# A change to a kernel

A Trainium2 kernel in Tile. Each change is traced through the code before it is run; then its result is given, and at the end why.

## The inputs

From the reference program:

~~~python
kernel_name = 'mk_gps_d2_gnn_r16_9b443a'
~~~

The reference program's inputs, by name, type and shape:

~~~text
x: float32 [625, 1024]
src: int32 [10000]
dst: int32 [10000]
L0_gnn_rms_w: float32 [1024]
L0_gnn_W_down: float32 [1024, 256]
L0_gnn_Wl: float32 [256, 256]
L0_gnn_Wr: float32 [256, 256]
L0_gnn_att: float32 [4, 64]
L0_gnn_W_up: float32 [256, 1024]
L0_mix_W_q: float32 [1024, 1024]
L0_mix_b_q: float32 [1024]
L0_mix_W_k: float32 [1024, 1024]
L0_mix_b_k: float32 [1024]
L0_mix_W_v: float32 [1024, 1024]
L0_mix_b_v: float32 [1024]
L0_mix_W_o: float32 [1024, 1024]
L0_mix_b_o: float32 [1024]
L0_ffn_w_gate: float32 [256, 1024]
L0_ffn_w_up: float32 [256, 1024]
L0_ffn_w_down: float32 [1024, 256]
L1_gnn_W_self0: float32 [1024, 1024]
L1_gnn_W_neigh0: float32 [1024, 1024]
L1_gnn_b0: float32 [1024]
L1_gnn_W_self1: float32 [1024, 1024]
L1_gnn_W_neigh1: float32 [1024, 1024]
L1_gnn_b1: float32 [1024]
L1_mix_Wq: float32 [1024, 1024]
L1_mix_bq: float32 [1024]
L1_mix_Wk: float32 [1024, 1024]
L1_mix_bk: float32 [1024]
L1_mix_Wv: float32 [1024, 1024]
L1_mix_bv: float32 [1024]
L1_mix_Wo: float32 [1024, 1024]
L1_mix_bo: float32 [1024]
L1_ffn_g1: float32 [1024]
L1_ffn_g2: float32 [1024]
L1_ffn_Wq: float32 [1024, 1024]
L1_ffn_Wkc: float32 [256, 1024]
L1_ffn_Wvc: float32 [256, 1024]
L1_ffn_Wo: float32 [1024, 1024]
L1_ffn_Wr: float32 [8, 1024]
L1_ffn_expert_bias: float32 [8]
L1_ffn_sW1: float32 [1024, 1024]
L1_ffn_sW2: float32 [1024, 1024]
L1_ffn_sW3: float32 [1024, 1024]
L1_ffn_eW1: float32 [8, 1024, 1024]
L1_ffn_eW2: float32 [8, 1024, 1024]
L1_ffn_eW3: float32 [8, 1024, 1024]
~~~

## The kernel

This version passes the check below. Parts that the changes do not touch are left out, as marked.

~~~python
from contextlib import ExitStack
import concourse.bass as bass
import concourse.tile as tile
from concourse import mybir
from concourse.masks import make_identity
from concourse._compat import with_exitstack
FP = mybir.dt.float32
BF = mybir.dt.bfloat16
HF = mybir.dt.float16
FR = mybir.dt.float32r
I32 = mybir.dt.int32
AF = mybir.ActivationFunctionType
ALU = mybir.AluOpType
AX = mybir.AxisListType
PSUM = bass.MemoryType.PSUM
DRAM = bass.MemoryType.DRAM
N = 625
NT = 5
P = 125
NP = 626
HN = 313
E = 10000
ET = E // P
EN = -(-E // 128)
EF = E // 128
ER = E - EF * 128
# ... lines 27 to 34 stand in the diff
LEAST, MOST = 1.0e-22, 1.0e16
MAGIC = 12582912.0
BIG = 1.5 * 2.0**35
def gps_kernel(tc: tile.TileContext, w: dict, out: bass.AP):
    again = attempt(tc, w, out, False)
    with tc.If(again > 0):
        attempt(tc, w, out, True)
@with_exitstack
def attempt(ctx: ExitStack, tc: tile.TileContext, w: dict, out: bass.AP, shifted: bool):
    nc = tc.nc
    const = ctx.enter_context(tc.tile_pool(name="const", bufs=1))
    dram = ctx.enter_context(tc.tile_pool(name="dram", bufs=1, space=DRAM))
    psums = []
    def ps1(name):
        pool, n = psums[-1]
        return pool.tile([128, 512], FP, tag="ps1", name=name, bufs=n)
    def ps2(name):
        return psums[-1][0].tile([128, 2, 512], FP, tag="ps2", name=name, bufs=3)
    ident = const.tile([128, 128], FP, name="ident")
    make_identity(nc, ident)
# ... lines 55 to 66 left out
    def test(col, src, n, pool):
        p, f = src.shape
        lo = pool.tile([128, n], FP, tag="lo", name="lo", bufs=1)[0:p, 0:f]
        hi = pool.tile([128, n], FP, tag="hi", name="hi", bufs=1)[0:p, 0:f]
        nc.vector.tensor_scalar(lo, src, LEAST, None, op0=ALU.is_ge)
        nc.vector.tensor_scalar(hi, src, MOST, None, op0=ALU.is_le)
        nc.vector.tensor_tensor(lo, lo, hi, op=ALU.mult)
        nc.vector.tensor_reduce(inside[0:p, col:col + 1], lo, AX.X, ALU.min)
    turn = [0]
    def copy(dst, src):
        turn[0] ^= 1
        if turn[0]:
            nc.vector.tensor_copy(dst, src)
        else:
            nc.scalar.activation(dst, src, AF.Copy)
    def rows(pool, src, lo, n, tag, bufs=2):
        t = pool.tile([128, n], FP, tag=tag, name=tag, bufs=bufs)
        nc.sync.dma_start(out=t, in_=src[:, lo:lo + n].to_broadcast([128, n]))
        return t
    class Half:
        def __init__(self, pool, src, c, tag="w", padded=None, now=True):
            v = src.rearrange("(k p) n -> p k n", p=128)
            self.parts = []
            def load():
                i = len(self.parts)
                t = pool.tile([128, 4, 512], FP, tag=tag, name="w", padded_shape=padded)
                self.parts.append(t)
                return nc.sync.dma_start(out=t, in_=v[:, 4 * i:4 * i + 4, c * 512:(c + 1) * 512])
            self.load = lambda: behind(load(), latest["pe"])
            if now:
                load()
                load()
        def __call__(self, k, lo=0, n=512):
            return self.parts[k // 4][:, k % 4, lo:lo + n]
    def group(dst, pairs):
        for i, (lhsT, rhs) in enumerate(pairs):
            made = nc.tensor.matmul(dst, lhsT=lhsT, rhs=rhs, start=(i == 0), stop=(i == len(pairs) - 1))
        latest["pe"] = made.ins.name
    class Quarter:
        def __init__(self, lo, *parts, n=256):
            self.tiles = {}
            self.n = n
            self.source = {name: [(src, k, lo + 512 * (name[1] == "2")) for src, k in parts[int(name[0]) - 1]]
                           for name in ("11", "12", "21", "22")}
        def room(self, name):
            self.tiles[name] = wpool.tile([128, 2048 // self.n, self.n], FP, tag="w",
                                          name="wq" + name)
        def load(self, *names):
            for name in names:
                self.room(name)
                at = 0
                for src, k, lo in self.source[name]:
                    n = k.stop - k.start
                    nc.sync.dma_start(out=self.tiles[name][:, at:at + n, :],
                                      in_=w[src].rearrange("(k p) n -> p k n", p=128)[:, k, lo:lo + self.n])
                    at += n
        def mix(self, dst, a, b, op):
            nc.vector.tensor_tensor(self.tiles[dst], self.tiles[a], self.tiles[b], op=op)
        def third(self):
            self.mix("12", "22", "12", ALU.subtract)
        def second(self):
            self.mix("2", "12", "11", ALU.add)
        def first(self):
            self.mix("11", "22", "2", ALU.subtract)
        def fourth(self):
            self.mix("21", "21", "2", ALU.subtract)
    def add(dst, a, b):
        nc.vector.tensor_tensor(dst, a, b, op=ALU.add)
    latest = {}
    def behind(ins, name):
        tc.add_manual_dep(ins.ins, name, mybir.DependencyInfo(mybir.DependencyClass.Sync,
                                                              mybir.DependencyReason.DATA), reason="pace")
        return ins
    def feat(name, pairs):
        p = ps2(name)
        for h in range(2):
            group(p[:, h, :HN], [(a, b[:, h * HN:(h + 1) * HN]) for a, b in pairs])
        return p[:, :, :HN]
    def halves(ap):
        return ap.rearrange("p (h n) -> p h n", h=2)
    def nodes(t):
        return slice(t * P, (t + 1) * P)
    def pad(T):
        nc.vector.memset(T[:, :, N:NP], 0.0)
    def transpose_in(T, t, src, finish=None):
        for h in range(2):
            p = ps1("ptr").rearrange("p (c n) -> p c n", c=4)
            for c in range(4):
                k = 4 * h + c
                nc.tensor.transpose(p[:, c, :P], src[:, k * 128:(k + 1) * 128], ident[:P, :P])
            dst = T[:, 4 * h:4 * h + 4, nodes(t)]
            if finish is None:
                copy(dst, p[:, :, :P])
            else:
                finish(dst, p[:, :, :P], h)
    def rows_dma(eng, dst, src):
        return [eng.dma_start(out=dst[lo:hi], in_=src[lo:hi]) for lo, hi in ((0, 112), (112, P))]
# ... lines 164 to 185 left out
    wpool = graph.enter_context(tc.tile_pool(name="w", bufs=6))
    big = graph.enter_context(tc.tile_pool(name="big", bufs=2))
    midp = graph.enter_context(tc.tile_pool(name="mid", bufs=4))
# ... lines 189 to 191 left out
    hand.enter_context(tc.manual_schedule(engines={
        mybir.EngineType.PE, mybir.EngineType.DVE, mybir.EngineType.Activation,
        mybir.EngineType.Pool, mybir.EngineType.SP}))
    do = Stream()
    hold = {}
    def mid(shape, name):
        return midp.tile(shape, FP, tag="mid", name=name)
    def bigT(name):
        return big.tile([128, KC, NP], FP, tag="big", name=name, padded_shape=[128, KC, 640])
    class LinearAttention:
# ... lines 202 to 208 left out
        def bias(self, src, c, tag):
            t = mix.tile([128, 512], FP, tag=tag, name=tag, bufs=1)
            self.rows_on.dma_start(out=t, in_=src[:, c * 512:(c + 1) * 512].to_broadcast([128, 512]))
            return t
        def weights(self, c):
            self.wk, self.wv = (Half(wpool, w[self.names[i]], c) for i in (1, 3))
        def biases(self, c):
            self.bk, self.bv = (self.bias(w[self.names[i]], c, tag) for i, tag in ((2, "bk_t"), (4, "bv_t")))
        def half(self, c, loaded=False, biased=False):
# ... lines 218 to 221 left out
            self.kf = mid([P, NT, 512], "kf")
            self.v = mid([P, NT, 4, 129], "v")
            nc.gpsimd.memset(self.v[:, :, :, 128:129], 1.0)
            self.kv.append(mix.tile([128, 4, 256], FP, tag="kv", name="kv", bufs=2))
        def key(self, t):
            kf, bk, wk = self.kf, self.bk, self.wk
            def pe():
                hold["pk", t] = ps2("pk")[:, 0, :] if self.large else ps1("pk")
                group(hold["pk", t][:P], [(self.xnT[:, k, nodes(t)], wk(k)) for k in range(KC)])
# ... lines 231 to 242 left out
        def value(self, t):
            v, bv, wv = self.v, self.bv, self.wv
            def pe():
                hold["pv", t] = ps2("pv")[:, 0, :] if self.large else ps1("pv")
                group(hold["pv", t][:P], [(self.xnT[:, k, nodes(t)], wv(k)) for k in range(KC)])
# ... lines 248 to 253 left out
        def states(self):
            kf, v, kv = self.kf, self.v, self.kv[-1]
            raw = mix.tile([128, 4, 129], FP, tag="raw", name="raw", bufs=1)
            def state(a):
                def pe():
                    hold["pkv", a] = ps1("pkv")
                    group(hold["pkv", a][:, :129], [(kf[:, t, a * 128:(a + 1) * 128], v[:, t, a, :])
# ... lines 261 to 263 left out
                def after2():
                    mask = blockmask.unsqueeze(1).to_broadcast([128, 4, 128])
                    nc.vector.tensor_tensor(kv[:, :, 0:128], raw[:, :, 0:128], mask, op=ALU.mult)
                    nc.vector.tensor_tensor(kv[:, :, 128:256], raw[:, :, 128:129].to_broadcast([128, 4, 128]), mask,
# ... lines 268 to 300 left out
    with ExitStack() as st0:
# ... lines 302 to 306 left out
        with ExitStack() as edges:
            pool = edges.enter_context(tc.tile_pool(name="l0e", bufs=1))
            psA = edges.enter_context(ExitStack())
            psums.append((psA.enter_context(tc.tile_pool(name="psA", bufs=1, space=PSUM)), 3))
            xin = big.tile([P, NT, D], FP, tag="big", name="xin")
# ... lines 312 to 332 left out
            nc.gpsimd.iota(places, pattern=[[1, NP]], base=0, channel_multiplier=0,
                           allow_small_or_imprecise_dtypes=True)
# ... lines 335 to 347 left out
            at = pool.tile([128, EN], I32, name="at")
# ... lines 349 to 364 left out
            part = dict(done=0, held=0)
# ... lines 366 to 374 left out
            def count():
                if part["held"] or part["done"] == EN:
                    return False
                lo, hi, t = counting[part["done"]]
# ... lines 379 to 384 left out
                def pe():
                    od, os = hold["hot"]
                    if t == lo:
                        part["pc"] = psums[-1][0].tile([128, NT, 512], FP, tag="pct", name="pct", bufs=1)
                    for j in range(NT):
                        made = nc.tensor.matmul(part["pc"][:P, j, :HN], lhsT=os[:, nodes(j)],
# ... lines 391 to 484 left out
            ring = big.tile([128, 10, 940], BF, tag="big", name="ring", padded_shape=[128, 10, 1024])
# ... lines 486 to 503 left out
            def gather(g, j, side):
                lo, n, p = groups[g]
                if j == 0 and side == 0:
                    ab[g] = [pool.tile([128, G, 256], FP, tag=k, name=k, bufs=5) for k in ("ga", "gb")]
                if j < n:
                    src, ix = ((xl_d, si), (xr_d, di))[side]
                    got = nc.gpsimd.indirect_dma_start(
                        out=ab[g][side][0:p, j, :], out_offset=None, in_=src[:, :],
                        in_offset=bass.IndirectOffsetOnAxis(ap=ix[0:p, lo + j:lo + j + 1], axis=0))
                    if j == 0 and side == 0 and "pe" in latest:
                        behind(got, latest["pe"])
            def score_group(g):
                lo, n, p = groups[g]
# ... lines 517 to 521 left out
            def scatter(last):
                if chunks and chunks[0][0] <= min(last, beat["raised"] - 1):
                    g, j = chunks.pop(0)
                    lo, n, p = groups[g]
# ... lines 526 to 562 left out
            def raise_all(last):
                while beat["raised"] <= min(last, beat["scored"] - 1):
                    lo, n, p = groups[beat["raised"]]
# ... lines 566 to 625 left out
            def mixed(t, ks=range(KC), keep=None, then=None, paced=True, cs=(0, 1)):
                for c in cs:
                    def pe(c=c):
                        if c == 0 and ks[0] == 0:
                            hold["px", t] = ps2("px1")
                        for k in ks:
                            made = nc.tensor.matmul(hold["px", t][:P, c, :], lhsT=oT[:, k, nodes(t)], rhs=wo[c](k),
# ... lines 633 to 689 left out
            made = [gu[:, :, 0:256], gu[:, :, 256:512], dn]
# ... lines 691 to 959 left out
    sage = mixed_up.enter_context(tc.tile_pool(name="sage", bufs=1, reuse_waits="tile"))
# ... lines 961 to 964 left out
    def degrees():
# ... lines 966 to 968 left out
        if not shifted:
            most = sage.tile([128, 1], FP, name="most")
# ... lines 971 to 974 left out
            nc.vector.tensor_tensor(inside[:, 1:2], inside[:, 1:2], most, op=ALU.mult)
    def inverses():
        def on_partitions():
            own = mix.tile([P, NP], FP, tag="qe", name="own", bufs=1)[:, 0:N].rearrange("p (t n) -> p t n", t=NT)
            nc.vector.tensor_tensor(own, dinv[:P, 0:N].rearrange("p (t n) -> p t n", t=NT),
                                    ident[:P, :P].unsqueeze(1).to_broadcast([P, NT, P]), op=ALU.mult)
            nc.vector.tensor_reduce(dinvT, own, AX.X, ALU.add)
        return [lambda: nc.vector.reciprocal(dinv, dinv), on_partitions]
    def split(src, high, low):
        nc.scalar.activation(high, src, AF.Copy)
        if not shifted:
            nc.vector.tensor_tensor(low, src, high.bitcast(FP), op=ALU.subtract)
# ... lines 987 to 994 left out
    xnh = [[midp.tile([P, NT, 512], NUM, tag="mid", name="xnh") for i in range(2)]]
    def rows_of(c, t):
# ... lines 997 to 1000 left out
        nc.vector.tensor_scalar(xh, x[:, t, c * 512:(c + 1) * 512], mv1[:, t, 0:1],
                                rs1[:, t:t + 1], op0=ALU.subtract, op1=ALU.mult)
# ... lines 1003 to 1013 left out
    xnh.append([midp.tile([P, NT, 512], NUM, tag="mid", name="xnh"), sage.tile([P, NT, 512], NUM, name="xnl")])
# ... lines 1015 to 1020 left out
    every = slice(0, KC)
    front, back = slice(0, 4), slice(4, KC)
    quarters = [Quarter(256 * i, [(a, every)], [(b, every)]) for a, b in (("W_self0", "W_neigh0"), ("W_self1", "L1_Wo"))
                for i in range(2)] + [Quarter(0, [("W_neigh1", front)], [("W_neigh1", back)], n=512)]
    def seven_products(i, p1, p2, p6, p7, p4, p5, p3, between={}):
        now, then = quarters[i], quarters[i + 1] if i + 1 < len(quarters) else None
        def other(name):
# ... lines 1028 to 1034 left out
        other(1)
        p2()
        now.first()
        other(2)
        p6()
        now.fourth()
        other(6)
# ... lines 1042 to 1044 left out
        other(7)
# ... lines 1046 to 1048 left out
        other(4)
# ... lines 1050 to 1054 left out
        other(5)
# ... lines 1056 to 1060 left out
    for k in range(KC):
# ... lines 1062 to 1067 left out
        if k % 4 == 0:
            meanT.append(mid([128, 4, NP], "meanT"))
        def pe():
            p = hold["pa"] = ps2("pa")
            for h in range(2):
                group(p[:, h, 0:HN + 1], [(xp[:, s, k % 4 * 128:k % 4 * 128 + 128],
                                           CTr[:, s, h * (HN - 1):h * (HN - 1) + HN + 1])
                                          for xp in xnh[k // 4][:1 if shifted else 2] for s in range(NT)])
        def after(k=k):
            m = meanT[k // 4][:, k % 4, :]
            for h in range(2):
                nc.vector.tensor_tensor(m[:, h * HN:(h + 1) * HN], hold["pa"][:, h, h:h + HN],
                                        dinv[:, h * HN:(h + 1) * HN], op=ALU.mult)
# ... lines 1081 to 1085 left out
    hT = [mid([128, 4, NP], "hT") for i in range(2)]
    b_t = [spool.tile([128, D], FP, name=f"b_t{i}") for i in range(2)]
    for b, name in zip(b_t, ("b1", "L1_bo")):
        nc.gpsimd.dma_start(out=b, in_=w[name].to_broadcast([128, D]))
    S1, S2, S4 = (spool.tile([128, KC, HN], FP, name=f"S{i}") for i in (1, 2, 4))
    head, tail = slice(0, HN), slice(HN, NP)
    S3 = xnT1[:, :, tail]
    def four(f):
        for j in range(2):
            f(slice(4 * j, 4 * j + 4), meanT[j])
    def sum1(k, mean):
        nc.vector.tensor_tensor(S1[:, k, :], xnT1[:, k, tail], mean[:, :, tail], op=ALU.add)
    def sum2(k, mean):
        nc.vector.tensor_tensor(S2[:, k, :], S1[:, k, :], xnT1[:, k, head], op=ALU.subtract)
    def sum3(k, mean):
        nc.vector.tensor_tensor(S3[:, k, :], xnT1[:, k, head], xnT1[:, k, tail], op=ALU.subtract)
    def sum4(k, mean):
        nc.vector.tensor_tensor(S4[:, k, :], mean[:, :, head], S2[:, k, :], op=ALU.subtract)
# ... lines 1104 to 1106 left out
    def quarter(i):
        q = quarters[i]
        kept = {}
        u = spool.tile([128, 2, HN], FP, tag="u", name="u", bufs=2)
        u3 = spool.tile([128, 2, HN], FP, tag="u", name="u3", bufs=2)
        def product(name, right, after):
            def pe():
                kept[0] = ps2("pw")
                for a in range(2):
                    wt = q.tiles[name]
                    group(kept[0][:, a, :HN], [(wt[:, k, a * 128:(a + 1) * 128], right[k]) for k in range(KC)])
            return lambda: do(None, pe, lambda: after(kept[0][:, :, :HN]))
# ... lines 1119 to 1146 left out
    early, late4 = slice(0, 2 * P), slice(2 * P, 4 * P)
    S1, S2 = (mid([128, KC, 2 * P], name) for name in ("S1", "S2"))
    S3, S4 = (spool.tile([128, KC, 2 * P], FP, name=name) for name in ("S3", "S4"))
    def sub(dst, a, b):
        nc.vector.tensor_tensor(dst, a, b, op=ALU.subtract)
    def by_four(f):
        for j in range(2):
            k = slice(4 * j, 4 * j + 4)
            f(k, hT[j], oT[:, k, :])
    def on_tokens(name, left, wt, n, parts, after):
        def pe():
            p = hold[name] = ps2(name)
            for j in range(2):
                dst = p[:P, j, :] if n == 512 else p[:P, 0, 256 * j:256 * j + 256]
                group(dst, [(left(k)[:, j * P:(j + 1) * P], wt()[:, k, :]) for k in range(parts)])
# ... lines 1162 to 1165 left out
    def rows_quarter(i):
        q = quarters[2 + i]
        u, u3 = (spool.tile([P, 2, 256], FP, tag="u", name=name, bufs=2) for name in ("u", "u3"))
        def at(c, rows):
            return x[:, rows:rows + 2, c * 512 + 256 * i:c * 512 + 256 * i + 256]
        def plus(dst, *parts):
            for part in parts:
                add(dst, dst, part)
# ... lines 1174 to 1181 left out
        def p7(p):
            add(u3, p, u)
            plus(at(0, 2), u3)
        def p5(p):
            plus(at(1, 2), p, u3)
            add(u, p, u)
        return [product("11", h_(early), lambda p: nc.scalar.activation(u, p, AF.Copy)),
                product("21", o_(early), lambda p: plus(at(0, 0), p, u)),
                product("2", S_(S2), lambda p: add(u, p, u)),
                product("12", S_(S3), p7),
                product("21", o_(late4), lambda p: plus(at(0, 2), p)),
                product("11", S_(S1), p5),
                product("22", S_(S4), lambda p: plus(at(1, 0), p, u))]
# ... lines 1195 to 1202 left out
    rows_d = dram.tile([N + 1, D], FP, name="rows_d")
    y_d = dram.tile([128 * NB, D], FP, name="y_d")
    attn = ctx.enter_context(ExitStack())
    pool = attn.enter_context(tc.tile_pool(name="attn", bufs=1, reuse_waits="tile"))
    def by_gain(dst, src, which, h, n):
        g = g_t[:, which, 4 * h:4 * h + 4].unsqueeze(2).to_broadcast([128, 4, n])
        nc.vector.tensor_tensor(dst, src, g, op=ALU.mult)
    g_t = few.tile([128, 2, KC], FP, name="g_t")
    nc.gpsimd.dma_start(out=g_t[:, 0, :], in_=w["g1"])
    nc.gpsimd.dma_start(out=g_t[:, 1, :], in_=w["g2"])
    zero = pool.tile([128, 256], FP, name="zero")
# ... lines 1214 to 1222 stand in the diff
    rs2 = few.tile([P, NT], FP, name="rs2")
    r1 = few.tile([P, NT], FP, name="r1")
    r2 = few.tile([P, NT], FP, name="r2")
    def norm_rows(t):
        st = pool.tile([P, 2, 6], FP, tag="st", name="st", bufs=2)
        for h in range(2):
            nc.vector.bn_stats(st[:, h, :], x[:, t, h * 512:(h + 1) * 512])
        nc.vector.bn_aggr(mv2[:, t, :], st)
        rs, rr = rs2[:, t:t + 1], r1[:, t:t + 1]
        nc.scalar.activation(rs, mv2[:, t, 1:2], AF.Sqrt, bias=eps_ln[:P], scale=1.0)
# ... lines 1233 to 1237 left out
        xs = hold["xs", t] = pool.tile([P, D], FP, tag="xs", name="xs", bufs=2)
        nc.vector.tensor_scalar(xs, x[:, t, :], mv2[:, t, 0:1], rr, op0=ALU.subtract, op1=ALU.mult)
    def turn_rows(T, t, which):
        xs = hold.pop(("xs", t))
        do(None, lambda: transpose_in(T, t, xs, lambda dst, src, h: by_gain(dst, src, which, h, P)))
    oT4 = pool.tile([128, KC, P], FP, name="oT4")
    nc.scalar.activation(oT4, oT[:, :, nodes(4)], AF.Copy)
    z = [big.tile([P, 2, NT, 512], NUM, tag="big", name="z") for c in range(2)]
    S12, S34 = (mid([128, 2, 4, 2 * P], name) for name in ("S12", "S34"))
    S1, S2, S3, S4 = (S[:, i] for S in (S12, S34) for i in range(2))
    wn1 = quarters[4]
    def z_last(c):
        def pe():
            hold["pz"] = ps1("pz")
            group(hold["pz"][:P], [(hT[k // 4][:, k % 4, nodes(4)], wn1.tiles[f"{1 + k // 4}{1 + c}"][:, k % 4, :])
                                   for k in range(KC)])
        do(None, pe, lambda: split(hold["pz"][:P], z[c][:, 0, 4, :], z[c][:, 1, 4, :]))
    def z_products():
        u, u3 = (pool.tile([P, D], FP, tag="xs", name=name, bufs=2).rearrange("p (j n) -> p j n", j=2)
# ... lines 1257 to 1273 left out
    def of_neighbours(t):
        def pe():
            p = hold["px"] = ps2("px3")
            for c in range(2):
                group(p[:P, c, :], [(CTr[:, s, nodes(t)], z[c][:, i, s, :]) for i in range(1 if shifted else 2)
# ... lines 1279 to 1283 left out
    def last_tile(c):
        ws, wo = (Half(wpool, w[name], c) for name in ("W_self1", "L1_Wo"))
        def now():
            def pe():
                hold["pr"] = ps2("pr")[:, 0, :]
                group(hold["pr"][:P], [(hT[k // 4][:, k % 4, nodes(4)], ws(k)) for k in range(KC)]
# ... lines 1290 to 1327 left out
    kvc = mid([128, 2 * NP + NT * 256], "kvc")
    kcT = kvc[:, 0:2 * NP].rearrange("p (a n) -> p a n", a=2)
    vc = kvc[:P, 2 * NP:].rearrange("p (t e) -> p t e", t=NT)
    wkc = wpool.tile([128, KC, 256], FP, tag="w", name="wkc")
    nc.sync.dma_start(out=wkc, in_=w["Wkc"].rearrange("(k p) n -> p k n", p=128))
    wvc = wpool.tile([128, KC, 256], FP, tag="w", name="wvc")
    nc.sync.dma_start(out=wvc, in_=w["Wvc"].rearrange("(k p) n -> p k n", p=128))
    wq = [Half(wpool, w["Wq"], c) for c in range(2)]
    def value(t):
        def pe():
            hold["pv"] = ps1("pvc")
            group(hold["pv"][:P, :256], [(nxT[:, k, nodes(t)], wvc[:, k, :]) for k in range(KC)])
        do(None, pe, lambda: copy(vc[:, t, :], hold["pv"][:P, :256]))
    def in_halves(name, pairs, dst):
        def piece(h):
            def pe():
                if h == 0:
                    hold[name] = ps2(name)
                group(hold[name][:, h, :HN], [(a, b[:, h * HN:(h + 1) * HN]) for a, b in pairs])
            do(None, pe, (lambda: copy(halves(dst), hold[name][:, :, :HN])) if h else None)
        return piece
    def query(head, a):
        dst = qT[head % 2][:, a, :]
# ... lines 1351 to 1353 left out
    for i in range(2):
        qT.append(mid([128, 2, NP], "qT"))
# ... lines 1356 to 1376 left out
    def shifted_attention():
        pT = big.tile([128, NT, D], FP, tag="big", name="pT")[:P, :, 0:NP]
        nc.gpsimd.memset(pT[:, :, N:NP], 0.0)
        def score(head, t):
            q = qT[head % 2]
            def pe():
                psc = hold["psc", t] = ps2("psc")
                for h in range(2):
                    group(psc[:P, h, :HN], [(q[:, a, nodes(t)], kcT[:, a, h * HN:(h + 1) * HN]) for a in range(2)])
            def after():
                psc = hold.pop(("psc", t))[:P, :, :HN]
# ... lines 1388 to 1394 left out
            def after2():
                pr, den = hold["pr", t]
                nc.vector.tensor_tensor(den, den, pr[:, N:NP], op=ALU.subtract)
# ... lines 1398 to 1400 left out
        def turn_scores(t):
            def pe():
                pr, _ = hold.pop(("pr", t))
                pp = hold["pp"] = [ps1("ppT").rearrange("p (c n) -> p c n", c=4) for i in range(2)]
                for s in range(NT):
                    nc.tensor.transpose(pp[s // 4][:P, s % 4, :P], pr[:, nodes(s)], ident[:P, :P])
# ... lines 1407 to 1411 left out
        def attend(head, a):
            def pe():
                hold["po", a] = feat("po", [(vc[:, s, a * 128:(a + 1) * 128], pT[:, s, :]) for s in range(NT)])
            do(None, pe, lambda: copy(halves(aT[:, 2 * head + a, :]), hold["po", a]))
        for head in range(4):
# ... lines 1417 to 1420 left out
                attend(head - 1, 0)
                attend(head - 1, 1)
            turn_scores(0)
            score(head, 2)
            turn_scores(1)
            score(head, 3)
            ahead[0](0)
            ahead[0](1)
            turn_scores(2)
            score(head, 4)
            turn_scores(3)
# ... lines 1432 to 1437 stand in the diff
        ring = big.tile([128, 8, 640], FP, tag="big", name="ring")
        recs = pool.tile([128, NP], FP, tag="pr", name="recs", bufs=3)
        nc.gpsimd.memset(recs, 1.0)
        def pT(head, s):
            return ring[:P, (NT * head + s) % 8, 0:NP]
        def score(head, s):
            q = qT[head % 2]
            def pe():
                psc = hold["psc", s] = ps2("psc")
                for h in range(2):
                    group(psc[:P, h, :HN], [(kcT[:, a, nodes(s)], q[:, a, h * HN:(h + 1) * HN]) for a in range(2)])
            def after():
                p = pT(head, s)
                nc.vector.tensor_scalar(halves(p), hold.pop(("psc", s))[:P, :, :HN], 16.0 * LIMIT, None, op0=ALU.min)
                nc.scalar.activation(p, p, AF.Exp, scale=1.0 / 16.0)
            def after2():
                if s == 1:
                    hold["den", head] = pool.tile([P, NP], FP, tag="xs", name="den", bufs=2, padded_shape=[P, D])
# ... lines 1456 to 1473 left out
        for head in range(4):
            ahead = [query(head + 1, a) for a in range(2)] if head < 3 else [lambda h: None] * 2
            score(head, 0)
            if head:
                denominators(head - 1)
            score(head, 1)
            if head:
                attend(head - 1, 0)
            score(head, 2)
            if head:
                attend(head - 1, 1)
# ... lines 1485 to 1493 stand in the diff
        attend(3, 1)
        for a in range(2):
            divide(3, a)
        c = pool.tile([128, NP], FP, tag="pr", name="c", bufs=3)
        nc.vector.tensor_scalar(c, recs, 1.0 / MOST, 1.0 / LEAST, op0=ALU.max, op1=ALU.min)
        nc.vector.tensor_tensor(c, c, recs, op=ALU.is_equal)
        nc.vector.tensor_reduce(inside[:, 2:3], c, AX.X, ALU.min)
    (shifted_attention if shifted else attention)()
    wo = [Half(wpool, w["Wo"], c) for c in range(2)]
    front, back = slice(0, 4), slice(4, KC)
# ... lines 1504 to 1509 left out
    wr = pool.tile([128, KC, NE], FP, name="wr")
    nc.gpsimd.dma_start(out=wr, in_=w["Wr"].rearrange("(k p) n -> p k n", p=128))
    xsum = {}
    def project(t):
        def prep():
            xs = hold["X", t] = pool.tile([128, D], FP, tag="yb", name="X", bufs=2)[:P]
            nc.vector.tensor_scalar(xs, x[:, t, :], mv2[:, t, 0:1], rs2[:, t:t + 1],
                                    op0=ALU.subtract, op1=ALU.mult)
        def pe():
            hold["pX", t] = ps2("pX2")
            for c in range(2):
                group(hold["pX", t][:P, c, :], [(aT[:, k, nodes(t)], wo[c](k)) for k in range(KC)])
        def after():
# ... lines 1523 to 1525 left out
            xs = hold["xs", t] = pool.tile([128, D], FP, tag="xg", name="xs", bufs=2)[:P]
            rr = r2[:, t:t + 1]
            nc.scalar.activation(xs, X, AF.Square, accum_out=rr)
            nc.scalar.activation(rr, rr, AF.Sqrt, bias=eps_6[:P], scale=1.0 / D)
# ... lines 1530 to 1541 left out
    S12, S34 = (mid([128, 2, 4, HN], name) for name in ("S12", "S34"))
    S1, S2, S3, S4 = (S[:, i] for S in (S12, S34) for i in range(2))
    def eighth(i):
        q = quarters[i]
        uu = mid([128, 4, 2, HN], "uu")
        kept = {}
        def product(name, right, after):
            def of(j):
                def pe():
                    kept[j] = ps2("ph13")
                    for a in range(2):
                        group(kept[j][:, a, :HN], [(q.tiles[name][:, 4 * j + k, a * 128:(a + 1) * 128], right[:, k, :])
                                                   for k in range(4)])
                do(None, pe, lambda: after(j, kept[j][:, :, :HN], uu[:, j], uu[:, 2 + j]))
            def both():
                of(0)
                of(1)
            return both
        def done(j, c, h, a, b):
            dst = hT[:, 4 * c + 2 * i:4 * c + 2 * i + 2, h]
            got = pool.tile([128, 2, HN], FP, tag="su", name="got", bufs=2)
            if j == 0:
                add(dst, a, b)
                nc.scalar.activation(got, dst, AF.Sigmoid)
                kept["gate"] = got
            else:
                add(got, a, b)
                for part in (kept["gate"], got):
                    nc.vector.tensor_tensor(dst, dst, part, op=ALU.mult)
# ... lines 1571 to 1587 left out
    nc.vector.tensor_tensor(S2, S1, tT[:, front, head], op=ALU.subtract)
# ... lines 1589 to 1593 left out
    nc.vector.tensor_tensor(S3, tT[:, front, head], tT[:, front, tail], op=ALU.subtract)
    eb_t = pool.tile([P, NE], FP, name="eb_t")
    nc.gpsimd.dma_start(out=eb_t, in_=w["expert_bias"].to_broadcast([P, NE]))
    lg = pool.tile([P, NT, NE], FP, name="lg")
    lgT = pool.tile([NE, NP], FP, name="lgT")
    def logits():
        hold["plT"] = ps2("plgT")
        for h in range(2):
            group(hold["plT"][:NE, h, :HN], [(wr[:, k, :], tT[:, k, h * HN:(h + 1) * HN]) for k in range(KC)])
    def turn_logits():
        pl = hold["pl"] = ps1("plg")
        for t in range(NT):
            nc.tensor.transpose(pl[:P, t * NE:(t + 1) * NE], lgT[:, nodes(t)], ident[:NE, :NE])
    num = pool.tile([P, NT, NE], FP, name="num")
    nc.gpsimd.iota(num, pattern=[[0, NT], [1, NE]], base=-99, channel_multiplier=0,
                   allow_small_or_imprecise_dtypes=True)
    before = pool.tile([P, P], FP, name="before")
# ... lines 1611 to 1619 stand in the diff
    token = pool.tile([P, 2, NT], HF, name="token")
    nc.gpsimd.iota(token, pattern=[[0, 2], [P, NT]], base=-N, channel_multiplier=1,
                   allow_small_or_imprecise_dtypes=True)
    place = pool.tile([128, 2, NT], I32, name="place")
    nc.gpsimd.memset(place, 0)
    do(None, logits, lambda: nc.vector.tensor_copy(halves(lgT), hold["plT"][:NE, :, :HN]))
    p6_()
    now.fourth()
    then.load("11")
    do(None, turn_logits)
    nc.vector.tensor_tensor(lg, hold["pl"][:P, 0:NT * NE].rearrange("p (t e) -> p t e", t=NT),
                            eb_t.unsqueeze(1).to_broadcast([P, NT, NE]), op=ALU.add)
    def wide(v):
        return v.unsqueeze(2).to_broadcast([P, NT, NE])
# ... lines 1634 to 1637 left out
    nc.vector.tensor_tensor(lg, lg, wide(m0), op=ALU.subtract)
# ... lines 1639 to 1643 left out
    for i in range(2):
        m = small(f"best{i}")
        nc.vector.tensor_reduce(m, lg, AX.X, ALU.max)
        hot = pool.tile([P, NT, NE], FP, name=f"hot{i}")
# ... lines 1648 to 1657 left out
    nc.vector.tensor_tensor(e2, best[1], best[0], op=ALU.subtract)
# ... lines 1659 to 1662 left out
    both = pool.tile([P, NT, NE], FP, name="both")
    nc.vector.tensor_tensor(both, hots[0], hots[1], op=ALU.add)
    flat = both.rearrange("p t e -> p (t e)")
    nc.vector.tensor_tensor(S4, tT[:, back, head], S2, op=ALU.subtract)
    p7_()
    then.load("22")
    def ranks():
        hold["prt"] = ps1("prt")
        group(hold["prt"][:P, 0:NT * NE], [(before, flat)])
        group(hold["prt"][:P, NT * NE:2 * NT * NE], [(ones[:P, :P], flat)])
        group(hold["prt"][:P, 2 * NT * NE:2 * NT * NE + 4], [(ones[:, :P], inside)])
    do(None, ranks)
    ptot = hold["prt"][:, NT * NE:2 * NT * NE]
    rank = pool.tile([P, NT + 1, NE], FP, name="rank")
    nc.vector.tensor_copy(rank[:, 0:NT, :], hold["prt"][:P, 0:NT * NE].rearrange("p (t e) -> p t e", t=NT))
    upto = pool.tile([P, NT + 1, NE], FP, name="upto")
    nc.vector.memset(upto[:, 0, :], 0.0)
    for t in range(NT):
        nc.vector.tensor_tensor(upto[:, t + 1, :], upto[:, t, :], ptot[:P, t * NE:(t + 1) * NE], op=ALU.add)
# ... lines 1682 to 1699 stand in the diff
        nc.vector.tensor_reduce(place_f[:, i, :], hots[i], AX.X, ALU.add)
    nc.vector.tensor_copy(place[:P], place_f)
    at = pool.tile([P, 2, 2 * NT], I32, name="at")
    flat = place[:P].rearrange("p i t -> p (i t)")
    nc.vector.tensor_scalar(at[:, 0, :], flat, 127, None, op0=ALU.bitwise_and)
    nc.vector.tensor_scalar(at[:, 1, :], flat, 7, None, op0=ALU.arith_shift_right)
    at_h = pool.tile([P, 2, 2 * NT], HF, name="at_h")
    nc.vector.tensor_copy(at_h, at)
    in_slot = pool.tile([P, 2 * NT, 128], HF, tag="xg", name="in_slot", bufs=2,
                        padded_shape=[P, 2 * NT + 6, 128])
    nc.vector.tensor_tensor(in_slot, count_up.unsqueeze(1).to_broadcast([P, 2 * NT, 128]),
                            at_h[:, 0, :].unsqueeze(2).to_broadcast([P, 2 * NT, 128]), op=ALU.is_equal)
    in_blk = pool.tile([P, 2 * NT, NB], HF, name="in_blk")
    nc.vector.tensor_tensor(in_blk, count_up[:, 0:NB].unsqueeze(1).to_broadcast([P, 2 * NT, NB]),
                            at_h[:, 1, :].unsqueeze(2).to_broadcast([P, 2 * NT, NB]), op=ALU.is_equal)
# ... lines 1715 to 1729 stand in the diff
        hold["psl"] = ps1("psl")
        group(hold["psl"][:, 0:NB], [(in_slot[:, i, :], in_blk[:, i, :]) for i in range(2 * NT)])
    do(None, tokens, lambda: nc.vector.tensor_scalar(slots, hold["psl"][:, 0:NB], float(N), None, op0=ALU.add))
    p5_()
    then.third()
    p3_()
    then.room("2")
    p1_, p2_, p6_, p7_, p4_, p5_, p3_ = eighth(1)
    p1_()
    then.second()
    p2_()
    then.first()
    p6_()
    then.fourth()
    p7_()
    p4_()
    p5_()
# ... lines 1747 to 1766 stand in the diff
            pu = ps2("pu")
            group(pu[:, 0, :], [(xgT[:, k, :], w1(k)) for k in range(KC)])
            group(pu[:, 1, :], [(xgT[:, k, :], w3(k)) for k in range(KC)])
            su = pool.tile([128, 512], FP, tag="su", name="su", bufs=2, padded_shape=[128, 2 * HN])
            nc.scalar.activation(su, pu[:, 0, :], AF.Sigmoid)
            nc.vector.tensor_tensor(su, pu[:, 0, :], su, op=ALU.mult)
            nc.vector.tensor_tensor(su, pu[:, 1, :], su, op=ALU.mult)
            p = ps1("phb").rearrange("p (c n) -> p c n", c=4)
            for a in range(4):
                nc.tensor.transpose(p[:, a, :], su[:, a * 128:(a + 1) * 128], ident)
            copy(hb[:, 4 * c:4 * c + 4, :], p)
        yb = pool.tile([128, D], FP, tag="yb", name="yb", bufs=2)
        py = ps2("pyb")
        for c in range(2):
            w2 = Half(midp, W2, c, tag="mid", padded=[128, 4, 645])
# ... lines 1782 to 1807 stand in the diff
            pair = []
            for i, (tag, n) in enumerate((("xg", 2), ("yb", 2))):
                yg = pool.tile([128, D], FP, tag=tag, name="yg", bufs=n)
                nc.gpsimd.indirect_dma_start(out=yg, out_offset=None, in_=y_d[:, :],
                                             in_offset=bass.IndirectOffsetOnAxis(ap=place[:, i, t:t + 1], axis=0))
                pair.append(yg)
            return pair
        def shared(t):
            for c in range(2):
                pp = ps1("py")
                group(pp[:P], [(hT[:, k, nodes(t)], sw2[k // 5][:, k % 5, c * 512:(c + 1) * 512])
# ... lines 1819 to 1836 left out
    return again
# ... lines 1838 to 1895 left out
def kernel(**inputs):
# ... lines 1897 to 1901 left out
    for name, a in _layout({k: np.asarray(v) for k, v in inputs.items()}).items():
        a = np.ascontiguousarray(a)
        arrays[f"in_{name}_dram"] = a
        args[name] = nc.dram_tensor(f"in_{name}_dram", a.shape, mybir.dt.from_np(a.dtype),
                                    kind="ExternalInput").ap()
    out = nc.dram_tensor("out_0_dram", (N, D), FP, kind="ExternalOutput").ap()
# ... lines 1908 to 1911 left out
~~~

## The check

Each version is built for the chip and then run in the instruction-level simulator with its race detector on. The run must end, and the outputs must be finite and agree with the reference within bounds. A version can fail by a data race, a semaphore race, a deadlock, NaN or inf, wrong values, a read of memory that it has not written, or a refusal by the build. The simulator fills memory that was never written with NaN and refuses most reads of bytes that still belong to an earlier tile. Tile gives a tile its slot at its first write; tiles of one tag take their slots in the order in which the code first writes them, while other ready work may be reordered; a deadlock over slots is found when the kernel is built. The race detector takes semaphore waits and drains, with what follows from them, as order. Queue order serves between TensorE's matmuls and transposes, except in the row-tile case below; on another engine it does not order a compute instruction's write after an earlier compute instruction's read, whatever the distance. It also counts as data races, when nothing orders them, two engines on one PSUM bank and 32-partition quadrant, reads included; two matmuls from different row tiles of one tiling mode into one bank and quadrant; and two Pool instructions in which different Q7 cores both read or both write the same 16 partitions, the cores being counted from each operand's start partition. A wait on an engine's compute instruction covers its earlier compute instructions. Most reads of SBUF or PSUM bytes last written under another tensor's name are refused, padding included.

## Change 1, to the kernel above

~~~diff
--- before.py
+++ after.py
@@ -27,8 +27,10 @@
 D = 1024
 KC = D // 128
 NE = 8
-NB = 17
-NB_MIN = 10
+NS = 20
+NW = 8
+NB = NS + 2 * NW
+WIDE = 192
 FAR = -1.0e30
 LIMIT = 60.0
 LINEAR = 20.0
@@ -1214,9 +1216,11 @@
     nc.gpsimd.memset(zero, 0.0)
     for k in range(4):
         nc.gpsimd.dma_start(out=rows_d[N:N + 1, k * 256:(k + 1) * 256], in_=zero[0:1, :])
-    for b in range(NB_MIN, NB):
-        nc.gpsimd.dma_start(out=y_d[b * 128:(b + 1) * 128, :].rearrange("p (a n) -> p a n", a=4),
-                            in_=zero.unsqueeze(1).to_broadcast([128, 4, 256]))
+    blank = y_d.rearrange("(p r) (a n) -> p r a n", p=128, a=4)
+    def clear(*parts):
+        for r in parts:
+            behind(nc.gpsimd.dma_start(out=blank[:, 4 * r:4 * r + 4].rearrange("p r a n -> p (r a) n"),
+                                       in_=zero.unsqueeze(1).to_broadcast([128, 16, 256])), latest["pe"])
     nxT = pool.tile([128, KC, NP], FP, name="nxT")
     nc.gpsimd.memset(nxT[:, :, N:NP], 0.0)
     mv2 = few.tile([P, NT, 2], FP, name="mv2")
@@ -1432,6 +1436,8 @@
             ahead[1](0)
             ahead[1](1)
             turn_scores(4)
+            clear(2 * head, 2 * head + 1)
+        clear(8)
         attend(3, 0)
         attend(3, 1)
     def attention():
@@ -1485,9 +1491,12 @@
             score(head, 3)
             ahead[0](0)
             ahead[0](1)
+            clear(2 * head)
             score(head, 4)
             ahead[1](0)
             ahead[1](1)
+            clear(2 * head + 1)
+        clear(8)
         do()
         attend(3, 0)
         denominators(3)
@@ -1611,9 +1620,11 @@
     nc.gpsimd.memset(before, 1.0)
     nc.gpsimd.affine_select(out=before, in_=before, pattern=[[1, P]], compare_op=ALU.is_gt, fill=0.0,
                             base=0, channel_multiplier=-1)
-    blk = pool.tile([P, NB, NE], FP, name="blk")
-    nc.gpsimd.iota(blk, pattern=[[1, NB], [0, NE]], base=0, channel_multiplier=0,
-                   allow_small_or_imprecise_dtypes=True)
+    blk = pool.tile([P, NS + NW, NE], FP, name="blk")
+    jobs = (slice(0, NS), slice(NS, NS + NW))
+    for job in jobs:
+        nc.gpsimd.iota(blk[:, job, :], pattern=[[1, job.stop - job.start], [0, NE]], base=0, channel_multiplier=0,
+                       allow_small_or_imprecise_dtypes=True)
     count_up = pool.tile([P, 128], HF, name="count_up")
     nc.gpsimd.iota(count_up, pattern=[[1, 128]], base=0, channel_multiplier=0,
                    allow_small_or_imprecise_dtypes=True)
@@ -1682,18 +1693,44 @@
     nblk = pool.tile([P, NE], I32, name="nblk")
     nc.vector.tensor_scalar(nblk, upto[:, NT, :], 127.0, None, op0=ALU.add)
     nc.vector.tensor_scalar(nblk, nblk, 7, None, op0=ALU.arith_shift_right)
-    ends = [pool.tile([P, NE], FP, name=f"ends{i}") for i in range(4)]
-    nc.vector.tensor_copy(ends[0], nblk)
-    first_blk = pool.tile([P, NE], FP, name="first_blk")
+    blocks = pool.tile([P, NE], FP, name="blocks")
+    nc.vector.tensor_copy(blocks, nblk)
+    ends = [pool.tile([P, 2, NE], FP, name=f"ends{i}") for i in range(4)]
+    single, wide_ = ends[0][:, 0, :], ends[0][:, 1, :]
+    nc.vector.scalar_tensor_tensor(wide_, blocks, -128.0, upto[:, NT, :], op0=ALU.mult, op1=ALU.add)
+    nc.vector.tensor_scalar(wide_, wide_, float(WIDE - 256), None, op0=ALU.is_le)
+    nc.vector.scalar_tensor_tensor(wide_, blocks, 2.0, wide_, op0=ALU.is_ge, op1=ALU.mult)
+    nc.vector.scalar_tensor_tensor(single, wide_, -2.0, blocks, op0=ALU.mult, op1=ALU.add)
     for i in range(3):
         d = 1 << i
-        nc.vector.tensor_copy(ends[i + 1][:, 0:d], ends[i][:, 0:d])
-        nc.vector.tensor_tensor(ends[i + 1][:, d:NE], ends[i][:, d:NE], ends[i][:, 0:NE - d], op=ALU.add)
+        nc.vector.tensor_copy(ends[i + 1][:, :, 0:d], ends[i][:, :, 0:d])
+        nc.vector.tensor_tensor(ends[i + 1][:, :, d:NE], ends[i][:, :, d:NE], ends[i][:, :, 0:NE - d], op=ALU.add)
+    first_blk = pool.tile([P, 2, NE], FP, name="first_blk")
     nc.vector.tensor_tensor(first_blk, ends[3], ends[0], op=ALU.subtract)
-    nc.vector.tensor_scalar(first_blk, first_blk, 128.0, None, op0=ALU.mult)
+    meta = pool.tile([P, NS + NW + 4], I32, name="meta")
+    counts = meta[:, NS + NW:NS + NW + 4]
+    nc.vector.tensor_copy(counts[:, 0:2], ends[3][:, :, NE - 1])
+    nc.vector.tensor_scalar(counts[:, 2:3], counts[:, 0:1], 2, None, op0=ALU.arith_shift_right)
+    nc.vector.tensor_scalar(counts[:, 0:1], counts[:, 0:1], 3, None, op0=ALU.bitwise_and)
+    shift = pool.tile([P, 1], FP, name="shift")
+    nc.vector.tensor_scalar(shift, counts[:, 0:1], -1.0, 4.0, op0=ALU.mult, op1=ALU.add)
+    nc.vector.tensor_scalar(first_blk[:, 0, :], first_blk[:, 0, :], shift, None, op0=ALU.add)
+    nc.vector.tensor_scalar(ends[3][:, 0, :], ends[3][:, 0, :], shift, None, op0=ALU.add)
+    other = pool.tile([P, NE], FP, name="other")
+    nc.vector.tensor_scalar(other, first_blk[:, 1, :], 2.0, float(NS + 2), op0=ALU.mult, op1=ALU.add)
+    nc.vector.tensor_tensor(other, other, blocks, op=ALU.subtract)
+    nc.vector.tensor_tensor(other, other, first_blk[:, 0, :], op=ALU.subtract)
+    for v in (other, single, first_blk[:, 0, :]):
+        nc.vector.tensor_scalar(v, v, 128.0, None, op0=ALU.mult)
+    def per_expert(v):
+        return v.unsqueeze(1).to_broadcast([P, NT, NE])
     rank = rank[:, 0:NT, :]
     nc.vector.tensor_tensor(rank, rank, upto[:, 0:NT, :], op=ALU.add)
-    nc.vector.tensor_tensor(rank, rank, first_blk.unsqueeze(1).to_broadcast([P, NT, NE]), op=ALU.add)
+    in_wide = pool.tile([P, NT, NE], FP, name="in_wide")
+    nc.vector.tensor_tensor(in_wide, rank, per_expert(single), op=ALU.is_ge)
+    nc.vector.tensor_tensor(in_wide, in_wide, per_expert(other), op=ALU.mult)
+    nc.vector.tensor_tensor(rank, rank, per_expert(first_blk[:, 0, :]), op=ALU.add)
+    nc.vector.tensor_tensor(rank, rank, in_wide, op=ALU.add)
     place_f = pool.tile([P, 2, NT], FP, name="place_f")
     for i in range(2):
         nc.vector.tensor_tensor(hots[i], hots[i], rank, op=ALU.mult)
@@ -1715,15 +1752,15 @@
     nc.vector.tensor_tensor(in_blk, in_blk, token.rearrange("p i t -> p (i t)").unsqueeze(2)
                             .to_broadcast([P, 2 * NT, NB]), op=ALU.mult)
     slots = pool.tile([128, NB], I32, name="slots")
-    nc.vector.tensor_tensor(blk, blk, ends[3].unsqueeze(1).to_broadcast([P, NB, NE]), op=ALU.is_ge)
-    exp_f = pool.tile([P, NB], FP, name="exp_f")
+    for i, job in enumerate(jobs):
+        nc.vector.tensor_tensor(blk[:, job, :], blk[:, job, :],
+                                ends[3][:, i:i + 1, :].to_broadcast([P, job.stop - job.start, NE]), op=ALU.is_ge)
+    exp_f = pool.tile([P, NS + NW], FP, name="exp_f")
     nc.vector.tensor_reduce(exp_f, blk, AX.X, ALU.add)
-    meta = pool.tile([P, NB + 2], I32, name="meta")
     within = pool.tile([P, 1], FP, name="within")
     nc.vector.tensor_reduce(within, hold["prt"][:P, 2 * NT * NE:2 * NT * NE + 4], AX.X, ALU.add)
-    nc.vector.tensor_scalar(meta[:, NB + 1:NB + 2], within, -1.0, 512.0, op0=ALU.mult, op1=ALU.add)
-    nc.vector.tensor_scalar(meta[:, 0:NB], exp_f, float(NE - 1), None, op0=ALU.min)
-    nc.vector.tensor_copy(meta[:, NB:NB + 1], ends[3][:, NE - 1:NE])
+    nc.vector.tensor_scalar(counts[:, 3:4], within, -1.0, 512.0, op0=ALU.mult, op1=ALU.add)
+    nc.vector.tensor_scalar(meta[:, 0:NS + NW], exp_f, float(NE - 1), None, op0=ALU.min)
     p4_()
     then.load("21")
     def tokens():
@@ -1747,20 +1784,28 @@
     p3_()
     do.flush()
     hand.close()
-    def block(b):
-        e = nc.values_load(meta[0:1, b:b + 1], engines=(mybir.EngineType.SP,), min_val=0, max_val=NE - 1,
+    def expert(i):
+        e = nc.values_load(meta[0:1, i:i + 1], engines=(mybir.EngineType.SP,), min_val=0, max_val=NE - 1,
                            skip_runtime_bounds_check_because="clamped to the experts' range on the chip")
-        W1, W3, W2 = (w["e" + k][bass.ds(e, 1)].rearrange("o a b -> (o a) b") for k in ("W1", "W3", "W2"))
-        xg = pool.tile([128, D], FP, tag="xg", name="xg", bufs=2)
+        return [w["e" + k][bass.ds(e, 1)].rearrange("o a b -> (o a) b") for k in ("W1", "W3", "W2")]
+    def take(b, n=128):
+        xg = pool.tile([128, D], FP, tag="xg", name="xg", bufs=2)[:n]
         nc.gpsimd.indirect_dma_start(out=xg, out_offset=None, in_=rows_d[:, :],
-                                     in_offset=bass.IndirectOffsetOnAxis(ap=slots[:, b:b + 1], axis=0))
-        xgT = pool.tile([128, KC, 128], FP, tag="xgT", name="xgT", bufs=2)
+                                     in_offset=bass.IndirectOffsetOnAxis(ap=slots[0:n, b:b + 1], axis=0))
+        return xg
+    def turned(name, xg, dst):
+        n = xg.shape[0]
         for h in range(2):
-            p = ps1("pxg").rearrange("p (c n) -> p c n", c=4)
+            p = ps1(name).rearrange("p (c n) -> p c n", c=4)[:, :, 0:n]
             for c in range(4):
                 k = 4 * h + c
-                nc.tensor.transpose(p[:, c, :], xg[:, k * 128:(k + 1) * 128], ident)
-            by_gain(xgT[:, 4 * h:4 * h + 4, :], p, 1, h, 128)
+                nc.tensor.transpose(p[:, c, :], xg[:, k * 128:(k + 1) * 128], ident[:n, :n])
+            by_gain(dst[:, 4 * h:4 * h + 4, :], p, 1, h, n)
+    def block(b):
+        W1, W3, W2 = expert(b)
+        xg = take(b)
+        xgT = pool.tile([128, KC, 128], FP, tag="xgT", name="xgT", bufs=2)
+        turned("pxg", xg, xgT)
         hb = pool.tile([128, KC, 128], FP, tag="hb", name="hb", bufs=2)
         for c in range(2):
             w1, w3 = Half(wpool, W1, c), Half(wpool, W3, c)
@@ -1782,26 +1827,75 @@
             group(py[:, c, :], [(hb[:, k, :], w2(k)) for k in range(KC)])
             copy(yb[:, c * 512:(c + 1) * 512], py[:, c, :])
         nc.scalar.dma_start(out=y_d[b * 128:(b + 1) * 128, :], in_=yb)
+    def wide_job(i):
+        W1, W3, W2 = expert(NS + i)
+        b = NS + 2 * i
+        xgT, hb, yT = (three[:, j] for j in range(3))
+        turned("pxg", take(b), xgT[:, :, 0:128])
+        turned("pxh", take(b + 1, WIDE - 128), xgT[:, :, 128:WIDE])
+        for c in range(2):
+            w1, w3 = Half(wpool, W1, c), Half(wpool, W3, c)
+            for m in (0, 2):
+                pu = ps2("puw")
+                for j, wt in enumerate((w1, w3)):
+                    for a in range(2):
+                        group(pu[:, j, a * WIDE:(a + 1) * WIDE], [(wt(k, (m + a) * 128, 128), xgT[:, k, :])
+                                                                  for k in range(KC)])
+                su = pool.tile([128, 2 * WIDE], FP, tag="su", name="su", bufs=2, padded_shape=[128, 2 * HN])
+                nc.scalar.activation(su, pu[:, 0, 0:2 * WIDE], AF.Sigmoid)
+                nc.vector.tensor_tensor(su, pu[:, 0, 0:2 * WIDE], su, op=ALU.mult)
+                nc.vector.tensor_tensor(hb[:, 4 * c + m:4 * c + m + 2, :],
+                                        pu[:, 1, 0:2 * WIDE].rearrange("p (a n) -> p a n", a=2),
+                                        su.rearrange("p (a n) -> p a n", a=2), op=ALU.mult)
+        for c in range(2):
+            w2 = Half(midp, W2, c, tag="mid", padded=[128, 4, 645])
+            for m in (0, 2):
+                p = ps1("pyT")[:, 0:2 * WIDE].rearrange("p (a n) -> p a n", a=2)
+                for a in range(2):
+                    group(p[:, a, :], [(w2(k, (m + a) * 128, 128), hb[:, k, :]) for k in range(KC)])
+                copy(yT[:, 4 * c + m:4 * c + m + 2, :], p)
+        for part, lo, n in ((b, 0, 128), (b + 1, 128, WIDE - 128)):
+            yb = pool.tile([128, D], FP, tag="yb", name="yb", bufs=2)[:n]
+            py = ps2("pyw")
+            for k in range(KC):
+                nc.tensor.transpose(py[:n, k // 4, (k % 4) * 128:(k % 4 + 1) * 128], yT[:, k, lo:lo + n], ident)
+            for c in range(2):
+                copy(yb[:, c * 512:(c + 1) * 512], py[:n, c, :])
+            nc.scalar.dma_start(out=y_d[part * 128:part * 128 + n, :], in_=yb)
+    def count_of(i, most):
+        at = NS + NW + i
+        return nc.values_load(meta[0:1, at:at + 1], min_val=0, max_val=most,
+                              skip_runtime_bounds_check_because="a count of at most 17 blocks, made on the chip")
+    def wides(i):
+        with tc.If(n_wide > i):
+            wide_job(i)
+            if i + 1 < NW:
+                wides(i + 1)
+    def odd(i):
+        with tc.If(n_odd > i):
+            block(3 - i)
+            if i < 2:
+                odd(i + 1)
+    def fours(i):
+        with tc.If(n_fours > i):
+            for b in range(4 * i + 4, 4 * i + 8):
+                block(b)
+            if 4 * i + 8 < NS:
+                fours(i + 1)
+    three = big.tile([128, 3, KC, WIDE], FP, tag="big", name="three")
+    n_wide = count_of(1, NW)
+    wides(0)
     sw2 = [big.tile([128, 5, D], FP, tag="big", name="sw2"), gpool.tile([128, 3, D], FP, tag="CT", name="sw2b")]
     sw2_v = w["sW2"].rearrange("(k p) n -> p k n", p=128)
-    def load_sw2():
-        for k in range(KC):
-            nc.sync.dma_start(out=sw2[k // 5][:, k % 5, :], in_=sw2_v[:, k, :])
-    for b in range(NB_MIN):
-        block(b)
-        if b == 1:
-            load_sw2()
-    count = nc.values_load(meta[0:1, NB:NB + 1], min_val=0, max_val=NB,
-                           skip_runtime_bounds_check_because="a sum of eight clamped counts of blocks")
-    def rest(b):
-        with tc.If(count > b):
-            block(b)
-            if b + 1 < NB:
-                rest(b + 1)
-    rest(NB_MIN)
+    for k in range(KC):
+        nc.sync.dma_start(out=sw2[k // 5][:, k % 5, :], in_=sw2_v[:, k, :])
+    n_odd = count_of(0, 3)
+    odd(0)
+    n_fours = count_of(2, 4)
+    fours(0)
     again = None
     if not shifted:
-        again = nc.values_load(meta[0:1, NB + 1:NB + 2], min_val=0, max_val=512,
+        again = nc.values_load(meta[0:1, NS + NW + 3:NS + NW + 4], min_val=0, max_val=512,
                                skip_runtime_bounds_check_because="512 less four sums of up to 128 ones and zeros")
     with tc.manual_schedule(engines={mybir.EngineType.PE, mybir.EngineType.DVE, mybir.EngineType.Pool}):
         def fetch(t):
~~~

### Trace

1. The hunks in order.
 - Constants: `NS = 20`, `NW = 8`, `NB = 36`, `WIDE = 192`; `NB_MIN` goes.
 - `clear`: nine Pool DMAs of zeros over `y_d`, each behind `latest["pe"]`.
 - Calls of `clear` in both attention variants.
 - `blk` becomes [P, 28, 8], filled by two iotas.
 - Routing arithmetic: `blocks`, `ends` [P, 2, 8], `first_blk`, `meta` [P, 32], `shift`, `other`, `in_wide`.
 - Expert numbers per job; counts in `meta` columns 28 to 31.
 - `block` is split into `expert`, `take` and `turned`.
 - `wide_job`, nested Ifs, tile `three` (tag "big"), the `sw2` load after `wides(0)`, and the index of `again`.

2. Clearing. `y_d` has 128 * 36 = 4608 rows. `"(p r) (a n) -> p r a n"` gives r = 36, a = 4, n = 256. Part r takes 4r to 4r+3; parts 0 to 8 cover 0 to 35. In `attention` the heads issue 0,1 / 2,3 / 4,5 / 6,7, then 8; the shifted variant does the same. The r step is 1024 and the a step 256 with count 4, so `(r a)` merges into [128, 16, 256], the shape of the broadcast `zero`. Each DMA has at most 2048 runs of 1 KiB, spread over 16 engines. The Pool wait names a PE instruction traced earlier, and later Pool work cannot be needed by that earlier instruction except through a backward dependency, so no cycle appears.

3. Are all rows read from `y_d` written? `place` is memset to 0, and only its first 125 partitions are replaced, so partitions 125 to 127 of the final gather fetch row 0. Block 0 is never computed now (lowest is block 1). Part 0 clears partition 0's rows 0 to 3, so row 0 is zero, under `y_d`'s own name. The later Scalar-queue writes overlap the clears, but both go through the tile `y_d`, whose accesses Tile orders.

4. Which experts are wide? `wide_` is count - 128*blocks, tested `<= -64`, times `blocks >= 2`. Count 129: blocks 2, -127, wide, singles 0; 129 rows fit 192. Count 192: -64, wide, exactly full. Count 193: -63, not wide, 2 singles. Count 320: blocks 3, -64, wide, one single plus 192. Count 0: 0 <= -64 is false. All eight experts may be wide (8 * 129 = 1032 <= 1250), so NW = 8 suffices.

5. Singles. Blocks total at most floor((1250 + 8*127)/128) = 17. `counts` is copied from `ends[3]` before the shift: S and the wide count. Column 2 takes S >> 2 before column 0 is masked by 3. `shift` = 4 - (S & 3).
 - S = 17: shift 3, blocks 3 to 19; odd count 1 runs block 3; four fours run 4 to 19.
 - S = 16: shift 4, blocks 4 to 19, no odd.
 - S = 7: shift 1, blocks 1 to 7; odd runs 3, 2, 1; one four runs 4 to 7.
 - S = 0: nothing runs.
 `fours` recurses while 4i + 8 < 20, so i = 0 to 3. The bounds 3, 4 and 8 of `count_of` hold.

6. Placement. `first_blk` is taken from unscaled `ends`, then its single row is shifted. `other` = 2*first_wide + 22 - blocks - first_single. For a token in the wide part the sum is rank + 128*first_single + 128*other = rank - 128*(blocks-2) + 128*(20 + 2*first_wide), the row inside the pair of blocks b = NS + 2i. `single` is scaled by 128 before `is_ge`; it aliases `ends[0]`, whose reads by the prefix sums and `first_blk` precede. For a non-wide expert, rank < 128*blocks keeps `in_wide` 0 for its tokens; other entries are multiplied by a zero `hots`. Largest block is 35, below `NB`; fp16 is exact there. `psl` uses 36 columns of a bank.

7. Expert numbers. Each iota starts at 0. Singles are compared with shifted ends, wides with unshifted wide ends. Counting ends at or below the job number yields its expert, empty experts being skipped. `meta[:, 0:28]` and columns 28 to 31 are disjoint and all written before `hand.close()`; `again` reads column 31, `counts[:, 3:4]`. The pointer scalar `shift` is fp32 [P, 1] and legal on the Vector engine.

8. `take` and `turned`. With n = 64, `xg` is 64 partitions, `slots[0:64]` feeds it, and the transpose uses `ident[:64, :64]` into `p[:, c, 0:64]`. Could short rows cause a row-tile clash? Operands all start at partition 0, and each PSUM tile receives one kind of transpose only, so different row tiles never meet in a bank. `by_gain` gets matching [128, 4, 64] operands.

9. `wide_job` PSUM. `pu[:, j, a*192:(a+1)*192]` uses columns 0 to 383 of one bank per j. The a = 1 group's start clears has_written bits over the bank, but the a = 0 group has ended; the Trainium skill's PSUM page says only bits are cleared, not data, so the sums stand. `pyT` behaves likewise. ACT's Sigmoid of bank 0 precedes the Vector product through `su`; the next Vector operation takes one PSUM input and one SBUF input, which is legal.

10. Contents of `three`. xgT is filled at 0:128 and 128:192; hb and yT at indices 4c+m for c in 0,1 and m in 0,2, two rows each, covering 0 to 7. Every read is of written bytes. `su` reads only its 384 columns. For n = 64 the output transpose reads `yT[:, k, 128:192]` and writes `py[:64]`; eight k's fill both banks' 512 columns, and `yb` is fully copied before its DMA.

11. Space. `three` is 3*8*192*4 = 18432 bytes against 20480 in the "big" slot. Small tiles add about 1.3 KB: `in_blk` 380, `blk` 352, `in_wide` 160, the rest under 500. The full total cannot be formed from the printed lines.

12. Slots. `three` is first written inside `If(n_wide > 0)`, and all later accesses are nested in that same If, so its lifetime ends with that unit. `sw2[0]` is created and first written afterwards, in code order. Even if a long-lived tile holds one "big" slot, `three` can give the other to `sw2`. If the branch is skipped, does `sw2` still wait for the slot's former user? The printed lines do not show how Tile joins the skipped path; Tile tracks the If as a discrete unit and owns these semaphores. The "xg" and "yb" tiles need the same joining between the conditional blocks and the gathers.

13. Names. `part` in `wide_job` is local, and `at` in `count_of` is local; the earlier dictionary `part` is not rebound. `other` in `seven_products` is a local function.

14. Weighing. Index arithmetic, initialisation, shapes and banks all close. The riskiest new access is `three` written conditionally and its slot passed to `sw2`; its closing line is `wides(0)` standing before the creation of `sw2`, with every use of `three` in the outer If. What remains is the small unsummed SBUF growth and that slot hand-over. The forecast is a pass.

Verdict before the run: it passes the check (chance of passing: 77 in 100).

### Result

The version passed the check. It also gave the right result on a Trainium2 chip.

## Why change 1 passed

A near version produced NaN or inf:

~~~text
NonfiniteError: y_d_5009 has 3072 nan elements, 2.34375% of the runs that the gather moves
~~~

From that version to this one:

~~~diff
--- before.py
+++ after.py
@@ -1217,4 +1217,9 @@
     for k in range(4):
         nc.gpsimd.dma_start(out=rows_d[N:N + 1, k * 256:(k + 1) * 256], in_=zero[0:1, :])
+    blank = y_d.rearrange("(p r) (a n) -> p r a n", p=128, a=4)
+    def clear(*parts):
+        for r in parts:
+            behind(nc.gpsimd.dma_start(out=blank[:, 4 * r:4 * r + 4].rearrange("p r a n -> p (r a) n"),
+                                       in_=zero.unsqueeze(1).to_broadcast([128, 16, 256])), latest["pe"])
     nxT = pool.tile([128, KC, NP], FP, name="nxT")
     nc.gpsimd.memset(nxT[:, :, N:NP], 0.0)
@@ -1432,4 +1437,6 @@
             ahead[1](1)
             turn_scores(4)
+            clear(2 * head, 2 * head + 1)
+        clear(8)
         attend(3, 0)
         attend(3, 1)
@@ -1485,7 +1492,10 @@
             ahead[0](0)
             ahead[0](1)
+            clear(2 * head)
             score(head, 4)
             ahead[1](0)
             ahead[1](1)
+            clear(2 * head + 1)
+        clear(8)
         do()
         attend(3, 0)
~~~

The change moves the work off block 0. Single jobs now run `block(3 - i)` for i = 0 to 2 and `range(4 * i + 4, 4 * i + 8)`, so the computed single blocks lie in 1 to 19, and wide pairs start at block 20. The final gather still reads 128 rows: `place` is memset to 0 and only `place[:P]` is replaced, so partitions 125 to 127 fetch row 0 of `y_d`. No expert job writes that row. `clear` does: its part 0, for partition 0, covers rows 0 to 3, and `clear(2 * head, 2 * head + 1)` or `clear(2 * head)` calls it at head 0.

The near version has no `clear`. Its message counts 3072 NaN elements in the gather from `y_d`, which is 3 rows of 1024 out of 128 × 1024 (2.34375 %). That fits the three padding partitions reading row 0, though the message does not print the row. The deciding rule, that the simulator fills memory that was never written with NaN, is the check's.

Before the change, `for b in range(NB_MIN): block(b)` always computed block 0, and blocks 10 to 16 were zeroed in advance, so row 0 was always written. What a chip would return without the clear is not run.

The trace in hindsight. The forecast was right. Step 3 decided it: partitions 125 to 127 fetch row 0, block 0 is no longer computed, and part 0 of `clear` zeroes that row. The near version's 3072 elements are three rows of 1024, as many as those partitions fetch. Step 11 formed no full space total, and step 12 left open how Tile joins a skipped branch before `sw2` takes a "big" slot. The pass settles that the build accepts the space and that the input tried ran without harm. Which branches that input took is not printed, so the skipped and taken cases are not each shown.

To carry over. When a change stops computing a block or row that used to be always written, look for padding indices that still point at it (here the zeros left in `place` above partition 124) and name the write that now fills it.
